# A change to a kernel

A Trainium2 kernel in raw Bass. Each change is traced through the code before it is run; then its result is given, and at the end why.

## The inputs

From the reference program:

~~~python
kernel_name = 'mk_gnn_ffn_d1_gnn_r64_172ed7'
~~~

The reference program's inputs, by name, type and shape:

~~~text
x: float32 [128, 768]
src: int32 [4096]
dst: int32 [4096]
L0_gnn_W1: float32 [768, 6144]
L0_gnn_a_src1: float32 [8, 768]
L0_gnn_a_dst1: float32 [8, 768]
L0_gnn_b1: float32 [6144]
L0_gnn_W2: float32 [6144, 768]
L0_gnn_a_src2: float32 [1, 768]
L0_gnn_a_dst2: float32 [1, 768]
L0_gnn_b2: float32 [768]
L0_ffn_Wg: float32 [768, 8]
L0_ffn_bg: float32 [8]
L0_ffn_W1: float32 [8, 768, 3072]
L0_ffn_b1: float32 [8, 3072]
L0_ffn_W2: float32 [8, 3072, 768]
L0_ffn_b2: float32 [8, 768]
L0_ffn_Wv: float32 [768]
L0_ffn_bv: float32 []
L0_ffn_Wm: float32 [768]
L0_ffn_bm: float32 []
L0_ffn_Wo: float32 [2, 768]
L0_ffn_bo: float32 [768]
L0_ffn_bk_scale: float32 []
~~~

## The kernel

This version passes the check below. Parts that the changes do not touch are left out, as marked.

~~~python
import concourse.bass as bass
from concourse import mybir
from contextlib import ExitStack
P = 128
N = 128
D = 768
HEADS = 8
EDGES = 4096
EXPERTS = 8
HID = 3072
KT = D // P
HB = D // 2
QU = HID // D
CAP = 64
ROUNDS = EXPERTS
SLOTS = 8
GRAINS = 4
POOL_GRAIN = 2
VECTOR_GRAINS = (0, 1, 3)
KEEP = 12
EPS = 1e-5
VMAX = 3.0
FCLAMP = 10.0
NEG = -1e30
FAR = 1e18
CL = 8
CH = N // CL
BACK = 32
CP = BACK + CH
CHUNK_SCALE = 2.3 ** -CL
GROUP = 4
SMALL = 10
GNN_HALVES = 2 * 2 * HEADS
ROUND_HALVES = 2 * 2 * QU
EARLY = 3
ATONCE = 6
UNITS = [("up", 0), ("up", 1), ("down", 0), ("up", 2), ("down", 1), ("up", 3), ("down", 2), ("down", 3)]
def gnn_moe_kernel(nc, x, src, dst, gw1, gas1, gad1, gb1, gw2, gas2, gad2, gb2,
                   wg, bg, w1, b1, w2, b2, wv, bv, wm, bm, wo, bo, bks, out):
    f32, f32r, bf16, i32 = mybir.dt.float32, mybir.dt.float32r, mybir.dt.bfloat16, mybir.dt.int32
    ALU, ACT = mybir.AluOpType, mybir.ActivationFunctionType
    AX = mybir.AxisListType.X
    V, S, G, T = nc.vector, nc.scalar, nc.gpsimd, nc.tensor
    ctx = ExitStack()
    with ctx:
        ctx.enter_context(nc.allow_non_contiguous_dma(reason="the gate's columns, 768 words each"))
        def sem(name):
            return ctx.enter_context(nc.semaphore(name))
        base = (nc.sbuf_base + 31) // 32 * 32
        ctx.enter_context(nc.sbuf_tensor("slab", [P, (nc.sbuf_usable_end - base - 64) // 4], f32))
        top = [base]
        def size(shape, dt):
            n = 2 if dt == bf16 else 4
            for s in shape[1:]:
                n *= s
            return (n + 31) // 32 * 32
        def place(name, shape, dt=f32):
            t = nc.alloc_sbuf_tensor_at(name, shape, dt, offset=top[0])
            top[0] += size(shape, dt)
            return t
        def region(tenants):
            first, end, got = top[0], top[0], []
            for tensors in tenants:
                top[0] = first
                got += [place(*t) for t in tensors]
                end = max(end, top[0])
            top[0] = end
            return got
# ... lines 69 to 88 left out
        att_rows, wo_rows, wv_rows = region([
            [("att_rows", [P, 2, 2, D])],
            [("wo_rows", [P, 2, D]), ("wv_rows", [P, D])]])
        att2_rows = place("att2_rows", [P, 2, D])
        bias_rows = place("bias_rows", [P, 2, D])
        x_sb = place("x_sb", [P, D])
        x1 = place("x1", [P, D])
# ... lines 96 to 112 left out
        later = place("later", [P, P])
        slot_no = place("slot_no", [P, 2, CAP])
        fold = place("fold", [P, CAP])
        ones = place("ones", [P, P])
# ... lines 117 to 119 left out
        gb1_T = place("gb1_T", [P, HEADS * KT])
        b1_rows = place("b1_rows", [96, 2, P])
        b1_T = place("b1_T", [P, EXPERTS + 1, QU * KT])
        b1_over = place("b1_over", [P, EXPERTS, QU * KT])
        b2_sb = place("b2_sb", [EXPERTS, D])
        gate_w = place("gate_w", [P, KT, EXPERTS + 1])
        gate_b = place("gate_b", [P, EXPERTS + 1])
        bv_c = place("bv_c", [P, 1])
        bk_c = place("bk_c", [P, 1])
        half_pow = place("half_pow", [P, 1])
        alpha = place("alpha", [P, 2, HEADS])
        alpha2 = place("alpha2", [P, 2, 1])
        small = place("small", [P, 64])
        e8 = place("e8", [P, EXPERTS])
        logit = place("logit", [P, EXPERTS + 1])
        prob = place("prob", [P, EXPERTS])
        hot_wide = place("hot_wide", [P, P])
        hot = hot_wide[:, 0:EXPERTS]
        best8 = place("best8", [P, EXPERTS])
        rank = place("rank", [P, EXPERTS + 2])
        over = place("over", [P, EXPERTS])
        route_f = place("route_f", [P, 2])
# ... lines 142 to 161 left out
        ps = ctx.enter_context(nc.psum_tensor("ps", [P, 8, 512], f32))
        def col(i, n=1):
            return small[:, i:i + n]
        SUM, MEAN, VAR, RSTD, MX, SS, RS = 0, 1, 2, 3, 4, 12, 20
        TOPP, VSUM, SCORE, VCOL, SMAX, IDX = 28, 29, 30, 32, 33, 34
        raw_in = [sem(f"raw_in{i}") for i in range(SLOTS)]
        used = sem("used")
        x_in, edges_in, small_in = sem("x_in"), sem("edges_in"), sem("small_in")
        early_in = sem("early_in")
        row_in = sem("row_in")
        spread = sem("spread")
# ... lines 173 to 188 left out
        onehot_ready, rank_done, hot_T_ready = sem("onehot_ready"), sem("rank_done"), sem("hot_T_ready")
        b2_ready = sem("b2_ready")
        route_ready, score_exp = sem("route_ready"), sem("score_exp")
        score_ready, score_turned, thr_ready, thr_done = (sem("score_ready"), sem("score_turned"),
                                                          sem("thr_ready"), sem("thr_done"))
        hi_ready, lo_ready, lo_pool = sem("hi_ready"), sem("lo_ready"), sem("lo_pool")
        upper_ready = sem("upper_ready")
        turned, biased_ready, gelu_done, hidden_ready = (sem("turned"), sem("biased_ready"),
                                                         sem("gelu_done"), sem("hidden_ready"))
        y_ready, scattered, ffn_added = sem("y_ready"), sem("scattered"), sem("ffn_added")
        place_ready, place_turned, place_T_ready = (sem("place_ready"), sem("place_turned"),
                                                    sem("place_T_ready"))
        gather_done, gathered_ready = sem("gather_done"), sem("gathered_ready")
        keep_ready = sem("keep_ready")
        last_dot, last_scaled, x1_done = sem("last_dot"), sem("last_scaled"), sem("x1_done")
        v_ready, v_turned = sem("v_ready"), sem("v_turned")
        cf_init, cf_ready, cf_moved = sem("cf_init"), sem("cf_ready"), sem("cf_moved")
        final_ready, out_done = sem("final_ready"), sem("out_done")
        def used_in(r, pos):
            return GRAINS * (2 * HEADS + 2 * QU * r + pos)
        def blocks(t):
            return t.rearrange("p (b c) -> p b c", b=2)
        block = ctx.enter_context(nc.Block())
        @block.sync
        def _(sp):
            def gnn_half(n):
                unit, half = n // 2, n % 2
                if unit < HEADS:
                    rows_ = gw1[half * 3 * P:(half + 1) * 3 * P, unit * D:(unit + 1) * D]
                else:
                    at = (unit - HEADS) * D + half * 3 * P
                    rows_ = gw2[at:at + 3 * P, :]
                return rows_.rearrange("(k p) c -> p k c", p=P)
            sp.dma_start(x_sb[:, :], x).then_inc(x_in, 16)
            for j, vectors in enumerate((gas1, gad1)):
                sp.dma_start(early_rows[0:1, :, j, :], vectors[0:EARLY, :].unsqueeze(0)).then_inc(early_in, 16)
            for n in range(GNN_HALVES):
                if n >= SLOTS:
                    sp.wait_ge(used, 2 * (n - SLOTS + 1))
                sp.dma_start(raw[:, n % SLOTS, :, :], gnn_half(n)).then_inc(raw_in[n % SLOTS], 16)
            def load_round(r, e, first=False):
                for i in range(ROUND_HALVES):
                    kind, q = UNITS[i // 2]
                    half = i % 2
                    if kind == "up":
                        view = w1[e, half * 3 * P:(half + 1) * 3 * P, q * D:(q + 1) * D]
                    else:
                        view = w2[e, q * D + half * 3 * P:q * D + (half + 1) * 3 * P, :]
                    if first and i < SLOTS:
                        sp.wait_ge(used, 2 * (GNN_HALVES + i - SLOTS + 1))
                    elif half == 0:
                        sp.wait_ge(lo_ready, 3 * (2 * QU * r + (i - SLOTS) // 2) + 2)
                    elif first:
                        sp.wait_ge(lo_ready, 3 * ((i - SLOTS) // 2) + 3)
                        sp.wait_ge(lo_pool, (i - SLOTS) // 2 + 1)
                    else:
                        sp.wait_ge(used, used_in(r, (i - SLOTS) // 2 + 1))
                    sp.dma_start(raw[:, i % SLOTS, :, :],
                                 view.rearrange("(k p) c -> p k c", p=P)).then_inc(raw_in[i % SLOTS], 16)
            load_round(0, 0, first=True)
            with sp.Fori(1, ROUNDS) as r:
                load_round(r, r)
            sp.wait_ge(route_ready, 1)
            rounds = sp.value_load(route[0:1, 0:1], min_val=ROUNDS, max_val=ROUNDS + 1)
            expert = sp.value_load(route[0:1, 1:2], min_val=0, max_val=EXPERTS - 1)
            with sp.If(rounds > ROUNDS):
                load_round(ROUNDS, expert)
            sp.end_ifs()
            sp.wait_ge(final_ready, 1)
            sp.dma_start(out, xc[:, :]).then_inc(out_done, 16)
            sp.wait_ge(out_done, 16)
        @block.gpsimd
        def _(pool):
# ... lines 262 to 264 left out
            def split_last(r, pos):
                slot = (2 * pos + 1) % SLOTS
                pool.wait_ge(hi_ready, GRAINS * (2 * QU * r + pos) + POOL_GRAIN + 1)
                G.tensor_tensor(wlo[:, POOL_GRAIN, :, :], raw[:, slot, :, 0:HB], whi[:, POOL_GRAIN, :, :].bitcast(f32),
                                ALU.subtract).then_inc(lo_pool, 1)
# ... lines 270 to 275 left out
            def fetch(i, landed):
                for j in range(2):
                    pool.dma_start(places[i][:, j, :], pairs[i][j]).then_inc(landed, 16)
# ... lines 279 to 284 left out
            for i in range(len(pairs)):
                if i >= EARLY:
                    pool.wait_ge(row_in, 32 * (max(i, HEADS - 1 if i >= ATONCE else ATONCE - 1) - EARLY + 1))
                if 2 <= i < HEADS:
                    pool.wait_ge(alpha_used, i - 1)
# ... lines 290 to 298 left out
                G.partition_broadcast(target.rearrange("p a c -> p (a c)"),
                                      places[i][:, 0:n, :].rearrange("p a c -> p (a c)")).then_inc(spread, 1)
                following = {EARLY: (ATONCE, ATONCE + 1), ATONCE: (HEADS,)}.get(i, (i + 1,) if i >= HEADS else ())
                for later_pair in following:
                    if later_pair < len(pairs):
                        pool.wait_ge(spread, i + 1)
                        fetch(later_pair, row_in)
            split_last(0, 0)
            pool.wait_ge(var_ready, 2)
            G.tensor_tensor(col(RSTD), col(VAR), half_pow[:, :], ALU.pow).then_inc(rstd_ready, 1)
            pool.wait_ge(spread, len(pairs))
            G.memset(cf_w[:, 0:2, :], 0.0).then_inc(cf_init, 1)
            G.memset(cf_s[:, 0, :], 0.0).then_inc(cf_init, 1)
# ... lines 312 to 319 left out
            def round_(r, first=0):
                for pos in range(first, 2 * QU):
                    split_last(r, pos)
# ... lines 323 to 327 left out
            pool.wait_ge(last_scaled, 1)
            G.tensor_tensor(x1[:, :], x1[:, :], ffn[:, :], ALU.add).then_inc(x1_done, 1)
        @block.scalar
        def _(act):
            act.dma_start(edges_i[:, 0, :], src.rearrange("(p j) -> p j", p=P)).then_inc(edges_in, 16)
            act.dma_start(edges_i[:, 1, :], dst.rearrange("(p j) -> p j", p=P)).then_inc(edges_in, 16)
            for target, view in (
                    (gb1_rows[:, :], gb1.rearrange("(j p) -> j p", p=P)),
# ... lines 336 to 343 left out
                    (bk_c[:, :], bks.to_broadcast([P, 1]))):
                act.dma_start(target, view).then_inc(small_in, 16)
            def take_xT(i):
                act.wait_ge(xT_done, 2 * i)
                S.copy(xT[:, 3:KT, :].rearrange("p k t -> p (k t)"), ps[:, 6, 0:HB]).then_inc(xT_second, 1)
            def split_high(r, pos, j):
                half, b = j // 2, j % 2
                slot = (2 * pos + half) % SLOTS
                if b == 0:
                    act.wait_ge(raw_in[slot], 16 * (GNN_HALVES // SLOTS + 2 * r + (2 * pos + half) // SLOTS + 1))
                S.copy(whi[:, j, :, :], raw[:, slot, :, b * HB:(b + 1) * HB]).then_inc(hi_ready, 1)
            def take_head(h):
                act.wait_ge(used, GRAINS * (h + 1))
                b = 2 * (h % 2)
                S.activation(blocks(h_sb[:, h, :]), ps[:, b:b + 2, 0:HB], ACT.Identity,
                             scale=col(RSTD)).then_inc(h_ready, 1)
            def exponents(a, n):
                act.wait_ge(att_shift, a + 1)
                S.activation(att_p[:, 0:n, :], att_e[:, 0:n, :], ACT.Exp).then_inc(att_exp, 1)
            def elu_exponent(k):
                act.wait_ge(elu_in, k + 1)
                S.activation(elu_e[:, k % 2, :, :], elu_e[:, k % 2, :, :], ACT.Exp).then_inc(elu_exp, 1)
            take_xT(1)
            act.wait_ge(rstd_ready, 1)
            for h in range(4):
                take_head(h)
            act.wait_ge(bias_done, 1)
            S.copy(gb1_T[:, :], ps[:, 4, 0:HEADS * KT])
            S.copy(b1_T[:, 0:EXPERTS, :].rearrange("p (g e) j -> p g (e j)", g=2),
# ... lines 373 to 383 left out
            for k in range(8, 16):
                elu_exponent(k)
            act.wait_ge(alpha_used, HEADS)
            act.wait_ge(agg_done, 2 * HEADS)
            for j in range(GRAINS):
                split_high(0, 0, j)
            act.wait_ge(used, GRAINS * 2 * HEADS)
            S.copy(blocks(h2_sb[:, :]), ps[:, 0:2, 0:HB]).then_inc(h2_ready, 1)
            act.wait_ge(att_shift, 3)
            S.activation(att_p[:, 0, :], att_e[:, 0, :], ACT.Exp, bias=col(MX)).then_inc(att_exp, 1)
            take_xT(2)
            act.wait_ge(gate_in, 1)
            S.activation(prob[:, :], prob[:, :], ACT.Exp)
            S.activation(col(SCORE), logit[:, EXPERTS:EXPERTS + 1], ACT.Exp, scale=-1.0).then_inc(gate_exp, 1)
            S.preload_act_table(ACT.Gelu_apprx_tanh)
            act.wait_ge(rank_done, 1)
            act.wait_ge(place_ready, 1)
            S.copy(place_T[:, :], ps[:, 7, 128:256]).then_inc(hot_T_ready, 1)
            def round_(r, first=False):
                def split_highs(pos, grains):
                    for j in grains:
                        act.wait_ge(used, used_in(r, pos - 1) + j + 1)
                        split_high(r, pos, j)
                def take_upper(q):
                    act.wait_ge(used, used_in(r, UNITS.index(("up", q)) + 1))
                    b = 2 * (q % 2)
                    S.copy(blocks(upper[:, q % 2, :]), ps[:, b:b + 2, 0:HB]).then_inc(upper_ready, 1)
                def gelu(q):
                    act.wait_ge(biased_ready, QU * r + q + 1)
                    S.activation(active[:, :, :], biased[:, :, :], ACT.Gelu_apprx_tanh).then_inc(gelu_done, 1)
                for pos, (kind, q) in enumerate(UNITS):
                    if kind == "up":
                        if first and q == 1:
                            split_highs(pos, range(2))
                            act.wait_ge(b2_ready, 1)
                            take_y(0)
                            split_highs(pos, range(2, GRAINS))
                        elif not (first and q == 0):
                            split_highs(pos, range(GRAINS))
                        if q == 0:
                            if not first:
                                take_y(r)
                        else:
                            take_upper(q - 1)
                    else:
                        split_highs(pos, range(2))
                        gelu(q)
                        split_highs(pos, range(2, 3))
                        if q == 0:
                            act.wait_ge(place_turned, r + 1)
                            S.copy(place_T[:, :], ps[:, 5, HB:512]).then_inc(place_T_ready, 1)
                        if q == QU - 2:
                            take_upper(QU - 1)
                        split_highs(pos, range(3, GRAINS))
            def take_y(n):
                act.wait_ge(used, used_in(n, 0))
                S.copy(blocks(y_sb[:, :]), ps[:, 6:8, 0:HB]).then_inc(y_ready, 1)
            round_(0, first=True)
            act.wait_ge(route_ready, 1)
            rounds = act.value_load(route[0:1, 0:1], min_val=ROUNDS, max_val=ROUNDS + 1)
            with act.Fori(1, rounds) as r:
                round_(r)
            take_y(rounds)
            act.wait_ge(last_dot, 1)
            S.activation(blocks(ffn[:, :]), ps[:, 4:6, 0:HB], ACT.Identity, scale=col(TOPP)).then_inc(last_scaled, 1)
        @block.vector
        def _(dve):
            steps = [0]
            def step(ins):
                steps[0] += 1
                ins.then_inc(dve_step, 1)
                dve.wait_ge(dve_step, steps[0])
            dve.wait_ge(iota_done, 2)
            V.tensor_copy(free_f[:, :], free_i[:, :])
            V.memset(ones[:, :], 1.0)
            V.memset(rank[:, EXPERTS + 1:EXPERTS + 2], 0.0)
            V.memset(hot_wide[:, EXPERTS:P], 0.0)
            step(V.tensor_copy(part_f[:, :], part_i[:, :]))
            V.tensor_scalar(later[:, :], free_f[:, :], part_f[:, :], None, ALU.is_gt)
            V.tensor_scalar(ident_b[:, :], free_f[:, :], part_f[:, :], None, ALU.is_equal)
            V.tensor_scalar(e8[:, :], free_f[:, 0:EXPERTS], -float(EXPERTS), None, ALU.add)
            for copy in range(2):
                V.tensor_scalar(slot_no[:, copy, :], free_f[:, 0:CAP], 1.0, None, ALU.add)
            step(V.tensor_scalar(ident[:, :], free_f[:, :], part_f[:, :], None, ALU.is_equal))
            V.tensor_tensor(fold[:, :], ident[:, 0:CAP], ident[:, CAP:2 * CAP], ALU.add).then_inc(consts, 1)
            def normalise(source, i):
                step(V.tensor_scalar(col(MEAN), col(SUM), 1.0 / D, None, ALU.mult))
                V.tensor_scalar(xc[:, :], source[:, :], col(MEAN), None, ALU.subtract).then_inc(xc_ready, 1)
                dve.wait_ge(xc_ready, i)
                step(V.tensor_tensor_reduce(out=xn[:, :], in0=xc[:, :], in1=xc[:, :], scale=1.0, scalar=0.0,
                                            op0=ALU.mult, op1=ALU.add, accum_out=col(SS)))
                V.tensor_scalar(col(VAR), col(SS), 1.0 / D, EPS, ALU.mult, ALU.add).then_inc(var_ready, 1)
            def take_xT(i):
                dve.wait_ge(xT_done, 2 * i - 1)
                V.tensor_copy(xT[:, 0:3, :].rearrange("p k t -> p (k t)"), ps[:, 5, 0:HB]).then_inc(xT_first, 1)
            dve.wait_ge(x_in, 16)
            step(V.reduce_sum(col(SUM), x_sb[:, :], AX))
# ... lines 481 to 484 left out
            def hot_edges(c):
                if c:
                    dve.wait_ge(hot_used, c)
                for j, target in ((0, src_hot), (1, dst_hot)):
                    last = V.tensor_tensor(target[:, :, :], free_f[:, :].unsqueeze(1).to_broadcast([P, 8, P]),
                                           edges_f[:, j, 8 * c:8 * c + 8].unsqueeze(2).to_broadcast([P, 8, P]),
                                           ALU.is_equal)
                last.then_inc(hot_ready, 1)
            def take_counts():
                dve.wait_ge(hot_used, 4)
                V.tensor_copy(counts[:, :], ps[:, 7, 0:P])
                step(V.tensor_scalar(mask_bias[:, :], ps[:, 7, 0:P], 0.0, NEG, ALU.is_equal, ALU.mult))
            def head_alpha(h):
                dve.wait_ge(h_ready, h + 1)
                dve.wait_ge(spread, h + 1)
                for j in range(2):
                    dot = V.tensor_tensor_reduce(out=xc[:, :], in0=h_sb[:, h, :], in1=att_rows[:, h % 2, j, :],
                                                 scale=1.0, scalar=0.0, op0=ALU.mult, op1=ALU.add,
                                                 accum_out=alpha[:, j, h:h + 1])
                    if j == 0:
                        step(dot)
                dot.then_inc(alpha_used, 1)
                dve.wait_ge(alpha_used, h + 1)
            def attention(a, n, dst_alpha, turned_at):
                R = ps[:, 4, 0:n * P].rearrange("p (h s) -> p h s", h=n)
# ... lines 510 to 523 left out
                V.tensor_copy(att_T[:, 0:n, :].rearrange("p h s -> p (h s)"), turned_at).then_inc(att_ready, 1)
            def split_low(r, pos, j):
                half, b = j // 2, j % 2
                slot = (2 * pos + half) % SLOTS
                dve.wait_ge(hi_ready, GRAINS * (2 * QU * r + pos) + j + 1)
                V.tensor_tensor(wlo[:, j, :, :], raw[:, slot, :, b * HB:(b + 1) * HB],
                                whi[:, j, :, :].bitcast(f32), ALU.subtract).then_inc(lo_ready, 1)
            def elu(k):
                shape = [P, 3, P]
                y, e = elu_y[:, k % 2, :, :], elu_e[:, k % 2, :, :]
                dve.wait_ge(agg_done, k + 1)
                if k >= 2:
                    dve.wait_ge(elu_ready, k - 1)
                step(V.tensor_tensor(y, ps[:, 5 + k % 2, 0:HB].rearrange("p (j t) -> p j t", j=3),
                                     gb1_T[:, 3 * k:3 * k + 3].unsqueeze(2).to_broadcast(shape), ALU.add))
                V.tensor_scalar(e, y, 0.0, None, ALU.min).then_inc(elu_in, 1)
                step(V.tensor_scalar(y, y, 0.0, None, ALU.max))
                if k % 8:
                    elu_out(k - 1)
            def elu_out(k):
                dve.wait_ge(elu_exp, k + 1)
                V.scalar_tensor_tensor(out=eluT[:, 3 * k:3 * k + 3, :], in0=elu_e[:, k % 2, :, :], scalar=-1.0,
                                       in1=elu_y[:, k % 2, :, :], op0=ALU.add, op1=ALU.add).then_inc(elu_ready, 1)
# ... lines 547 to 585 left out
            elu_out(7)
            dve.wait_ge(spread, HEADS + 2)
            V.tensor_tensor(x1[:, :], x_sb[:, :], bias_rows[:, 0, :], ALU.add)
            attention(1, GROUP, alpha[:, 1, GROUP:2 * GROUP], ps[:, 4, 0:512])
# ... lines 590 to 594 left out
            dve.wait_ge(h2_ready, 1)
            dve.wait_ge(spread, HEADS + 1)
            for j in range(2):
                dot = V.tensor_tensor_reduce(out=xc[:, :], in0=h2_sb[:, :],
# ... lines 599 to 632 left out
            step(V.tensor_reduce(col(IDX), best8[:, :], AX, ALU.min))
            V.tensor_scalar(hot, e8[:, :], col(IDX), None, ALU.is_equal).then_inc(onehot_ready, 1)
            V.tensor_scalar(prob[:, :], logit[:, 0:EXPERTS], col(SMAX), None, ALU.subtract).then_inc(gate_in, 1)
            dve.wait_ge(rank_done, 1)
# ... lines 637 to 639 left out
            V.tensor_scalar(place_now[:, :], slot_no[:, :, :].rearrange("p a j -> p (a j)"), rank[:, 0:1],
                            None, ALU.is_equal).then_inc(place_ready, 1)
            dve.wait_ge(place_ready, 1)
            V.reduce_sum(route_f[:, 0:1], over[:, :], AX)
            step(V.tensor_tensor_reduce(out=best8[:, :], in0=over[:, :], in1=free_f[:, 0:EXPERTS], scale=1.0,
# ... lines 645 to 651 left out
            V.reciprocal(col(TOPP), col(SS))
            def take_gathered(r_done, bank):
                dve.wait_ge(gather_done, r_done)
                view = ps[:, bank, 0:HB].rearrange("p (k j) -> p k j", k=KT)
                V.tensor_copy(gathered[:, :, 0:CAP], view).then_inc(gathered_ready, 1)
                dve.wait_ge(gathered_ready, 2 * r_done - 1)
                V.tensor_tensor(gathered[:, :, CAP:P], view, gathered[:, :, 0:CAP].bitcast(f32),
                                ALU.subtract).then_inc(gathered_ready, 1)
            take_gathered(1, 5)
            dve.wait_ge(score_turned, 1)
            step(V.tensor_copy(score_row[:, 0, :], ps[0:1, 4, 0:P]))
            step(V.max(top16[:, 0:8], score_row[:, 0, :]))
            step(V.match_replace(out=score_row[:, 1, :], in_to_replace=top16[:, 0:8],
                                 in_values=score_row[:, 0, :], imm_value=-1.0))
            V.max(top16[:, 8:16], score_row[:, 1, :]).then_inc(thr_ready, 1)
            def take_threshold():
                dve.wait_ge(thr_done, 1)
                V.tensor_scalar(keep[:, :], col(SCORE), ps[:, 4, P:P + 1], None, ALU.is_ge).then_inc(keep_ready, 1)
            def prepare_end():
                dve.wait_ge(keep_ready, 1)
                V.tensor_scalar(own_step[:, :], step_mask[:, :], keep[:, :], None, ALU.mult)
                step(V.tensor_tensor_reduce(out=best8[:, :], in0=over[:, :], in1=rank[:, 0:EXPERTS], scale=1.0,
                                            scalar=0.0, op0=ALU.mult, op1=ALU.add, accum_out=rank[:, 8:9]))
                step(V.tensor_scalar(rank[:, 8:9], rank[:, 8:9], -float(CAP), None, ALU.add))
                step(V.tensor_tensor(b1_over[:, :, :], b1_T[:, 0:EXPERTS, :],
                                     over[:, :].unsqueeze(2).to_broadcast([P, EXPERTS, QU * KT]), ALU.mult))
                step(V.reduce_sum(b1_T[:, EXPERTS, :], b1_over[:, :, :].rearrange("p e j -> p j e"), AX))
            def scale_rows():
                dve.wait_ge(small_in, 16 * SMALL)
                dve.wait_ge(spread, HEADS + 3)
                V.tensor_scalar(wo_rows[:, 0, :], wo_rows[:, 0, :], bk_c[:, :], None, ALU.mult)
                V.tensor_scalar(wo_rows[:, 1, :], wo_rows[:, 1, :], bk_c[:, :], -1.0, ALU.mult, ALU.mult)
                V.scalar_tensor_tensor(out=x1[:, :], in0=bias_rows[:, 1, :], scalar=bk_c[:, :], in1=x1[:, :],
                                       op0=ALU.mult, op1=ALU.add)
            def add_ffn(n):
                dve.wait_ge(scattered, n)
                dve.wait_ge(ffn_added, n)
                V.tensor_tensor(blocks(ffn[:, :]), ps[:, 4:6, 0:HB], blocks(ffn[:, :]),
                                ALU.add).then_inc(ffn_added, 1)
            def round_(r, first=False):
                def add_bias(q):
                    dve.wait_ge(turned, QU * r + q + 1)
                    V.tensor_tensor(biased[:, :, :], ps[:, 4, 0:HB].rearrange("p (k j) -> p k j", k=KT),
                                    b1_T[:, bass.ds(r, 1), q * KT:(q + 1) * KT].rearrange("p o k -> p (o k)")
                                    .unsqueeze(2).to_broadcast([P, KT, CAP]),
                                    ALU.add).then_inc(biased_ready, 1)
                def split_hidden(q):
                    dve.wait_ge(gelu_done, QU * r + q + 1)
                    V.tensor_copy(hidden[:, q % 2, :, 0:CAP], active[:, :, :]).then_inc(hidden_ready, 1)
                    dve.wait_ge(hidden_ready, 2 * (QU * r + q) + 1)
                    V.tensor_tensor(hidden[:, q % 2, :, CAP:P], active[:, :, :],
                                    hidden[:, q % 2, :, 0:CAP].bitcast(f32), ALU.subtract).then_inc(hidden_ready, 1)
                for pos, (kind, q) in enumerate(UNITS):
                    g0, g1, g3 = VECTOR_GRAINS
                    if kind == "up":
                        if first and q == 0:
                            continue
                        split_low(r, pos, g0)
                        if first and q == 1:
                            take_threshold()
                        if q == 1 and not first:
                            add_ffn(r + 1)
                        split_low(r, pos, g1)
                        if q == 1 and first:
                            add_ffn(1)
                        split_low(r, pos, g3)
                        if q == 2:
                            dve.wait_ge(place_turned, r + 1)
                            V.tensor_scalar(place_now[:, :], slot_no[:, :, :].rearrange("p a j -> p (a j)"),
                                            rank[:, bass.ds(r + 1, 1)], None, ALU.is_equal).then_inc(place_ready, 1)
                    else:
                        split_low(r, pos, g0)
                        add_bias(q)
                        split_low(r, pos, g1)
                        split_hidden(q)
                        split_low(r, pos, g3)
                        if q == QU - 2:
                            take_gathered(r + 2, 5)
                        if first and q == 2:
                            prepare_end()
                        if first and q == 3:
                            scale_rows()
            V.memset(ffn[:, :], 0.0).then_inc(ffn_added, 1)
            round_(0, first=True)
            dve.wait_ge(route_ready, 1)
            rounds = dve.value_load(route[0:1, 0:1], min_val=ROUNDS, max_val=ROUNDS + 1)
            with dve.Fori(1, rounds) as r:
                round_(r)
            dve.wait_ge(spread, HEADS + 4)
            dve.wait_ge(ffn_added, rounds + 1)
            V.tensor_tensor_reduce(out=xc[:, :], in0=ffn[:, :], in1=wv_rows[:, :], scale=1.0, scalar=0.0,
                                   op0=ALU.mult, op1=ALU.add, accum_out=col(VSUM))
            step(V.scalar_tensor_tensor(out=x1[:, :], in0=ffn[:, :], scalar=col(TOPP), in1=x1[:, :], op0=ALU.mult,
                                        op1=ALU.add))
            dve.wait_ge(scattered, rounds + 1)
            V.tensor_tensor_reduce(out=blocks(xc[:, :]), in0=ps[:, 4:6, 0:HB], in1=blocks(wv_rows[:, :]), scale=1.0,
                                   scalar=0.0, op0=ALU.mult, op1=ALU.add, accum_out=col(VCOL)).then_inc(last_dot, 1)
            dve.wait_ge(last_dot, 1)
            step(V.tensor_tensor(col(VCOL), col(VCOL), col(VSUM), ALU.add))
            step(V.scalar_tensor_tensor(out=col(VCOL), in0=col(VCOL), scalar=col(TOPP), in1=bv_c[:, :], op0=ALU.mult,
                                        op1=ALU.add))
            step(V.tensor_scalar(col(VCOL), col(VCOL), VMAX, -VMAX, ALU.min, ALU.max))
# ... lines 754 to 799 left out
            step(V.reciprocal(cf_e[:, :], cf_e[:, :]))
            V.tensor_tensor(cf_g[:, :, :], cf_c[:, :, :], cf_e[:, :].unsqueeze(2).to_broadcast([CH, CL, 2]),
                            ALU.mult).then_inc(cf_ready, 1)
            dve.wait_ge(cf_moved, 4)
            step(V.tensor_tensor(cf_f[:, :, :], ps[:, 7, 0:2 * CL].rearrange("p (j c) -> p j c", j=CL),
                                 own_step[:, :].unsqueeze(2).to_broadcast([P, CL, 2]), ALU.mult))
            step(V.reduce_sum(feats[:, :], cf_f[:, :, :].rearrange("p j c -> p c j"), AX))
            step(V.tensor_scalar(feats[:, :], feats[:, :], FCLAMP, -FCLAMP, ALU.min, ALU.max))
            dve.wait_ge(x1_done, 1)
            step(V.scalar_tensor_tensor(out=x1[:, :], in0=wo_rows[:, 0, :], scalar=feats[:, 0:1], in1=x1[:, :],
                                        op0=ALU.mult, op1=ALU.add))
            V.scalar_tensor_tensor(out=xc[:, :], in0=wo_rows[:, 1, :], scalar=feats[:, 1:2], in1=x1[:, :],
                                   op0=ALU.mult, op1=ALU.add).then_inc(final_ready, 1)
        @block.tensor
        def _(pe):
            def turn_x(i):
                pe.wait_ge(xc_ready, i)
                for half in range(2):
                    for k in range(3):
                        c = (3 * half + k) * P
                        last = T.transpose(ps[:, 5 + half, k * P:(k + 1) * P], xc[:, c:c + P], ident[:, :])
                    last.then_inc(xT_done, 1)
            pe.wait_ge(consts, 1)
            turn_x(1)
            def raw_ready(n):
                pe.wait_ge(raw_in[n % SLOTS], 16 * (n // SLOTS + 1))
            def head_up(h, halves=(0, 1)):
                if h >= 2 and 0 in halves:
                    pe.wait_ge(h_ready, h - 1)
                for half in halves:
# ... lines 830 to 839 left out
            def scores(a, n, source):
                if a:
                    pe.wait_ge(att_ready, a)
                for h in range(n):
                    last = T.matmul(ps[:, 4, h * P:(h + 1) * P], source(h).to_broadcast([P, P]), ident[:, :],
                                    start=True, stop=True)
                last.then_inc(att_scores, 1)
            def turn_weights(a, n, first):
                pe.wait_ge(att_prob, a + 1)
                for h in range(n):
                    last = T.transpose(ps[:, 4, first + h * P:first + (h + 1) * P], att_p[:, h, :], ident[:, :])
                last.then_inc(att_turned, 1)
            def aggregate(k):
                h = k // 2
                pe.wait_ge(att_ready, h // GROUP + 1)
                if k >= 2:
                    pe.wait_ge(elu_in, k - 1)
                for j in range(3):
                    c = (3 * (k % 2) + j) * P
                    last = T.matmul(ps[:, 5 + k % 2, j * P:(j + 1) * P], h_sb[:, h, c:c + P],
                                    att_T[:, h % GROUP, :], start=True, stop=True)
                last.then_inc(agg_done, 1)
            def head_down(h, halves=(0, 1)):
                for half in halves:
                    pe.wait_ge(elu_ready, 2 * h + half + 1)
                    n = 2 * (HEADS + h) + half
                    raw_ready(n)
                    for k in range(3):
                        for b in range(2):
                            last = T.matmul(ps[:, b, 0:HB], eluT[:, KT * h + 3 * half + k, :],
                                            raw[:, n % SLOTS, k, b * HB:(b + 1) * HB],
                                            start=(h == 0 and half == 0 and k == 0),
                                            stop=(h == HEADS - 1 and half == 1 and k == 2))
                    last.then_inc(used, 2)
            def turn_biases():
                pe.wait_ge(small_in, 16 * SMALL)
                T.transpose(ps[:, 4, 0:HEADS * KT], gb1_rows[:, :], ident[0:HEADS * KT, 0:HEADS * KT])
                for g in range(2):
                    last = T.transpose(ps[:, 4, 192 + 96 * g:288 + 96 * g], b1_rows[:, g, :], ident[0:96, 0:96])
                last.then_inc(bias_done, 1)
            def count_edges(c):
                pe.wait_ge(hot_ready, c + 1)
                for j in range(8):
                    last = T.matmul(ps[:, 7, 0:P], dst_hot[:, j, :], src_hot[:, j, :],
                                    start=(c == 0 and j == 0), stop=False)
                if c == 3:
                    last = T.matmul(ps[:, 7, 0:P], ident_b[:, :], ident_b[:, :], start=False, stop=True)
                last.then_inc(hot_used, 1)
# ... lines 888 to 956 left out
            def gather(bank):
                for k in range(KT):
                    last = T.matmul(ps[:, bank, k * CAP:(k + 1) * CAP], xn[:, k * P:(k + 1) * P],
                                    place_now[:, 0:CAP], start=True, stop=True)
                last.then_inc(gather_done, 1)
            pe.wait_ge(xn_ready, 1)
            pe.wait_ge(place_ready, 1)
            gather(5)
            pe.wait_ge(score_ready, 1)
            T.matmul(ps[0:1, 4, 0:P], col(SCORE), ident[:, :], start=True, stop=True).then_inc(score_turned, 1)
            def threshold():
                pe.wait_ge(thr_ready, 1)
                T.matmul(ps[:, 4, P:P + 1], ones[0:1, :], top16[0:1, KEEP - 1:KEEP], start=True,
                         stop=True).then_inc(thr_done, 1)
            def first_y():
                pe.wait_ge(hot_T_ready, 1)
                for b in range(2):
                    last = T.matmul(ps[:, 6 + b, 0:HB], ident[0:EXPERTS, :], b2_sb[:, b * HB:(b + 1) * HB],
                                    start=True, stop=True)
                last.then_inc(b2_ready, 1)
            def round_(r, first=False):
                unit0 = 2 * QU * r
                def stream(pos, stationary, bank, first, last_, grains=range(GRAINS)):
                    for j in grains:
                        half, b = j // 2, j % 2
                        if j == POOL_GRAIN:
                            pe.wait_ge(lo_pool, unit0 + pos + 1)
                        else:
                            pe.wait_ge(lo_ready, 3 * (unit0 + pos) + VECTOR_GRAINS.index(j) + 1)
                        for k in range(3):
                            for part in (whi, wlo):
                                last = T.matmul(ps[:, bank + b, 0:HB], stationary[:, 3 * half + k, :],
                                                part[:, j, k, :],
                                                start=(first and half == 0 and k == 0 and part is whi),
                                                stop=(last_ and half == 1 and k == 2 and part is wlo))
                        last.then_inc(used, 1)
                def turn_upper(q):
                    pe.wait_ge(upper_ready, QU * r + q + 1)
                    for k in range(KT):
                        last = T.matmul(ps[:, 4, k * CAP:(k + 1) * CAP], upper[:, q % 2, k * P:(k + 1) * P],
                                        fold[:, :], start=True, stop=True)
                    last.then_inc(turned, 1)
                def up(q, grains):
                    stream(UNITS.index(("up", q)), gathered, 2 * (q % 2), True, True, grains)
                def down(q, grains):
                    if 0 in grains:
                        pe.wait_ge(hidden_ready, 2 * (QU * r + q + 1))
                    stream(UNITS.index(("down", q)), hidden[:, q % 2, :, :], 6, q == 0, q == QU - 1, grains)
                pe.wait_ge(gathered_ready, 2 * r + 2)
                up(0, range(GRAINS))
                if first:
                    threshold()
                    first_y()
                    up(1, range(2))
                    pe.wait_ge(keep_ready, 1)
                    scatter(0)
                    up(1, range(2, 3))
                else:
                    scatter(r)
                    up(1, range(3))
                pe.wait_ge(ffn_added, r + 2)
                T.transpose(ps[:, 5, HB:512], place_now[:, :], ident[:, :]).then_inc(place_turned, 1)
                turn_upper(0)
                up(1, range(3, GRAINS))
                down(0, range(GRAINS))
                up(2, range(2))
                turn_upper(1)
                up(2, range(2, GRAINS))
                down(1, range(GRAINS))
                up(3, range(2))
                turn_upper(2)
                up(3, range(2, GRAINS))
                pe.wait_ge(place_ready, r + 2)
                pe.wait_ge(place_T_ready, r + 1)
                gather(5)
                down(2, range(2))
                turn_upper(3)
                down(2, range(2, GRAINS))
                down(3, range(GRAINS))
            def scatter(n):
                pe.wait_ge(y_ready, n + 1)
                for b in range(2):
                    last = T.matmul(ps[:, 4 + b, 0:HB], place_T[:, :], y_sb[:, b * HB:(b + 1) * HB],
                                    start=True, stop=True)
                last.then_inc(scattered, 1)
            round_(0, first=True)
            pe.wait_ge(route_ready, 1)
            rounds = pe.value_load(route[0:1, 0:1], min_val=ROUNDS, max_val=ROUNDS + 1)
            with pe.Fori(1, rounds) as r:
                round_(r)
            scatter(rounds)
            pe.wait_ge(v_ready, 1)
            T.matmul(ps[0:CP, 7, 0:CL], to_forward[:, :], v_steps[:, :], start=True, stop=False)
            T.matmul(ps[0:CP, 7, 0:CL], to_back[:, :], v_steps[:, ::-1], start=False, stop=True).then_inc(v_turned, 1)
            pe.wait_ge(cf_ready, 1)
            T.matmul(ps[0:2, 7, 0:16 * CH], direction[:, :], cf_m[:, :, :].rearrange("p c m -> p (c m)"),
                     start=True, stop=True).then_inc(cf_moved, 1)
            pe.wait_ge(cf_ready, 2)
            T.matmul(ps[0:CP, 7, 0:4 * CH], to_chunks[:, :], cf_s[:, :, :].rearrange("p c m -> p (c m)"),
                     start=True, stop=True).then_inc(cf_moved, 1)
# ... lines 1057 to 1064 left out
_SHAPES = {
# ... lines 1066 to 1073 left out
def kernel(**inputs):
# ... lines 1075 to 1080 left out
    for name, shape in _SHAPES.items():
        a = _np.ascontiguousarray(inputs[name]).reshape(shape)
        arrays[f"in_{name}"] = a
        args.append(nc.dram_tensor(f"in_{name}", shape, _mybir.dt.from_np(a.dtype), kind="ExternalInput").ap())
    out = nc.dram_tensor("out", (N, D), _mybir.dt.float32, kind="ExternalOutput").ap()
# ... lines 1086 to 1089 left out
~~~

## The check

Each version is built for the chip and then run in the instruction-level simulator with its race detector on. The run must end, and the outputs must be finite and agree with the reference within bounds. A version can fail by a data race, a semaphore race, a deadlock, NaN or inf, wrong values, a read of memory that it has not written, or a refusal by the build. The simulator fills memory that was never written with NaN and refuses most reads of bytes that still belong to an earlier tile. The race detector takes semaphore waits and drains, with what follows from them, as order. Queue order serves between TensorE's matmuls and transposes, except in the row-tile case below; on another engine it does not order a compute instruction's write after an earlier compute instruction's read, whatever the distance. It also counts as data races, when nothing orders them, two engines on one PSUM bank and 32-partition quadrant, reads included; two matmuls from different row tiles of one tiling mode into one bank and quadrant; and two Pool instructions in which different Q7 cores both read or both write the same 16 partitions, the cores being counted from each operand's start partition. A wait on an engine's compute instruction covers its earlier compute instructions. Most reads of SBUF or PSUM bytes last written under another tensor's name are refused, padding included.

## Change 1, to the kernel above

~~~diff
--- before.py
+++ after.py
@@ -126,6 +126,7 @@
         gate_b = place("gate_b", [P, EXPERTS + 1])
         bv_c = place("bv_c", [P, 1])
         bk_c = place("bk_c", [P, 1])
+        minus_bk = place("minus_bk", [P, 1])
         half_pow = place("half_pow", [P, 1])
         alpha = place("alpha", [P, 2, HEADS])
         alpha2 = place("alpha2", [P, 2, 1])
@@ -199,7 +200,7 @@
         place_ready, place_turned, place_T_ready = (sem("place_ready"), sem("place_turned"),
                                                     sem("place_T_ready"))
         gather_done, gathered_ready = sem("gather_done"), sem("gathered_ready")
-        keep_ready = sem("keep_ready")
+        keep_ready, minus_ready, wo_scaled = sem("keep_ready"), sem("minus_ready"), sem("wo_scaled")
         last_dot, last_scaled, x1_done = sem("last_dot"), sem("last_scaled"), sem("x1_done")
         v_ready, v_turned = sem("v_ready"), sem("v_turned")
         cf_init, cf_ready, cf_moved = sem("cf_init"), sem("cf_ready"), sem("cf_moved")
@@ -412,29 +413,23 @@
                     act.wait_ge(biased_ready, QU * r + q + 1)
                     S.activation(active[:, :, :], biased[:, :, :], ACT.Gelu_apprx_tanh).then_inc(gelu_done, 1)
                 for pos, (kind, q) in enumerate(UNITS):
-                    if kind == "up":
-                        if first and q == 1:
-                            split_highs(pos, range(2))
-                            act.wait_ge(b2_ready, 1)
-                            take_y(0)
-                            split_highs(pos, range(2, GRAINS))
-                        elif not (first and q == 0):
-                            split_highs(pos, range(GRAINS))
-                        if q == 0:
-                            if not first:
-                                take_y(r)
-                        else:
-                            take_upper(q - 1)
-                    else:
-                        split_highs(pos, range(2))
-                        gelu(q)
-                        split_highs(pos, range(2, 3))
-                        if q == 0:
-                            act.wait_ge(place_turned, r + 1)
-                            S.copy(place_T[:, :], ps[:, 5, HB:512]).then_inc(place_T_ready, 1)
-                        if q == QU - 2:
-                            take_upper(QU - 1)
-                        split_highs(pos, range(3, GRAINS))
+                    if first and pos == 0:
+                        continue
+                    split_highs(pos, range(1))
+                    if pos >= 2 and UNITS[pos - 2][0] == "up":
+                        gelu(UNITS[pos - 2][1])
+                    split_highs(pos, range(1, 3))
+                    if pos == 0:
+                        take_y(r)
+                    elif UNITS[pos - 1][0] == "up":
+                        take_upper(UNITS[pos - 1][1])
+                    split_highs(pos, range(3, GRAINS))
+                    if first and pos == 1:
+                        act.wait_ge(b2_ready, 1)
+                        take_y(0)
+                    if pos == 2:
+                        act.wait_ge(place_turned, r + 1)
+                        S.copy(place_T[:, :], ps[:, 5, HB:512]).then_inc(place_T_ready, 1)
             def take_y(n):
                 act.wait_ge(used, used_in(n, 0))
                 S.copy(blocks(y_sb[:, :]), ps[:, 6:8, 0:HB]).then_inc(y_ready, 1)
@@ -446,6 +441,10 @@
             take_y(rounds)
             act.wait_ge(last_dot, 1)
             S.activation(blocks(ffn[:, :]), ps[:, 4:6, 0:HB], ACT.Identity, scale=col(TOPP)).then_inc(last_scaled, 1)
+            act.wait_ge(spread, HEADS + 3)
+            act.wait_ge(minus_ready, 1)
+            S.activation(wo_rows[:, 0, :], wo_rows[:, 0, :], ACT.Identity, scale=bk_c[:, :])
+            S.activation(wo_rows[:, 1, :], wo_rows[:, 1, :], ACT.Identity, scale=minus_bk[:, :]).then_inc(wo_scaled, 1)
         @block.vector
         def _(dve):
             steps = [0]
@@ -668,7 +667,9 @@
                 dve.wait_ge(thr_done, 1)
                 V.tensor_scalar(keep[:, :], col(SCORE), ps[:, 4, P:P + 1], None, ALU.is_ge).then_inc(keep_ready, 1)
             def prepare_end():
+                dve.wait_ge(small_in, 16 * SMALL)
                 dve.wait_ge(keep_ready, 1)
+                V.tensor_scalar(minus_bk[:, :], bk_c[:, :], -1.0, None, ALU.mult).then_inc(minus_ready, 1)
                 V.tensor_scalar(own_step[:, :], step_mask[:, :], keep[:, :], None, ALU.mult)
                 step(V.tensor_tensor_reduce(out=best8[:, :], in0=over[:, :], in1=rank[:, 0:EXPERTS], scale=1.0,
                                             scalar=0.0, op0=ALU.mult, op1=ALU.add, accum_out=rank[:, 8:9]))
@@ -676,13 +677,6 @@
                 step(V.tensor_tensor(b1_over[:, :, :], b1_T[:, 0:EXPERTS, :],
                                      over[:, :].unsqueeze(2).to_broadcast([P, EXPERTS, QU * KT]), ALU.mult))
                 step(V.reduce_sum(b1_T[:, EXPERTS, :], b1_over[:, :, :].rearrange("p e j -> p j e"), AX))
-            def scale_rows():
-                dve.wait_ge(small_in, 16 * SMALL)
-                dve.wait_ge(spread, HEADS + 3)
-                V.tensor_scalar(wo_rows[:, 0, :], wo_rows[:, 0, :], bk_c[:, :], None, ALU.mult)
-                V.tensor_scalar(wo_rows[:, 1, :], wo_rows[:, 1, :], bk_c[:, :], -1.0, ALU.mult, ALU.mult)
-                V.scalar_tensor_tensor(out=x1[:, :], in0=bias_rows[:, 1, :], scalar=bk_c[:, :], in1=x1[:, :],
-                                       op0=ALU.mult, op1=ALU.add)
             def add_ffn(n):
                 dve.wait_ge(scattered, n)
                 dve.wait_ge(ffn_added, n)
@@ -701,36 +695,29 @@
                     dve.wait_ge(hidden_ready, 2 * (QU * r + q) + 1)
                     V.tensor_tensor(hidden[:, q % 2, :, CAP:P], active[:, :, :],
                                     hidden[:, q % 2, :, 0:CAP].bitcast(f32), ALU.subtract).then_inc(hidden_ready, 1)
-                for pos, (kind, q) in enumerate(UNITS):
-                    g0, g1, g3 = VECTOR_GRAINS
-                    if kind == "up":
-                        if first and q == 0:
-                            continue
-                        split_low(r, pos, g0)
-                        if first and q == 1:
-                            take_threshold()
-                        if q == 1 and not first:
-                            add_ffn(r + 1)
-                        split_low(r, pos, g1)
-                        if q == 1 and first:
-                            add_ffn(1)
-                        split_low(r, pos, g3)
-                        if q == 2:
-                            dve.wait_ge(place_turned, r + 1)
-                            V.tensor_scalar(place_now[:, :], slot_no[:, :, :].rearrange("p a j -> p (a j)"),
-                                            rank[:, bass.ds(r + 1, 1)], None, ALU.is_equal).then_inc(place_ready, 1)
-                    else:
-                        split_low(r, pos, g0)
-                        add_bias(q)
-                        split_low(r, pos, g1)
-                        split_hidden(q)
-                        split_low(r, pos, g3)
-                        if q == QU - 2:
-                            take_gathered(r + 2, 5)
-                        if first and q == 2:
-                            prepare_end()
-                        if first and q == 3:
-                            scale_rows()
+                g0, g1, g3 = VECTOR_GRAINS
+                for pos in range(2 * QU):
+                    if first and pos == 0:
+                        continue
+                    split_low(r, pos, g0)
+                    if first and pos == 1:
+                        take_threshold()
+                    if pos >= 2 and UNITS[pos - 2][0] == "up":
+                        split_hidden(UNITS[pos - 2][1])
+                    split_low(r, pos, g1)
+                    split_low(r, pos, g3)
+                    if pos == (1 if first else 0):
+                        add_ffn(r + 1)
+                    if pos >= 1 and UNITS[pos - 1][0] == "up":
+                        add_bias(UNITS[pos - 1][1])
+                    if pos == 3:
+                        dve.wait_ge(place_turned, r + 1)
+                        V.tensor_scalar(place_now[:, :], slot_no[:, :, :].rearrange("p a j -> p (a j)"),
+                                        rank[:, bass.ds(r + 1, 1)], None, ALU.is_equal).then_inc(place_ready, 1)
+                    if first and pos == 5:
+                        prepare_end()
+                    if pos == 2 * QU - 1:
+                        take_gathered(r + 2, 5)
             V.memset(ffn[:, :], 0.0).then_inc(ffn_added, 1)
             round_(0, first=True)
             dve.wait_ge(route_ready, 1)
@@ -741,6 +728,9 @@
             dve.wait_ge(ffn_added, rounds + 1)
             V.tensor_tensor_reduce(out=xc[:, :], in0=ffn[:, :], in1=wv_rows[:, :], scale=1.0, scalar=0.0,
                                    op0=ALU.mult, op1=ALU.add, accum_out=col(VSUM))
+            dve.wait_ge(small_in, 16 * SMALL)
+            step(V.scalar_tensor_tensor(out=x1[:, :], in0=bias_rows[:, 1, :], scalar=bk_c[:, :], in1=x1[:, :],
+                                        op0=ALU.mult, op1=ALU.add))
             step(V.scalar_tensor_tensor(out=x1[:, :], in0=ffn[:, :], scalar=col(TOPP), in1=x1[:, :], op0=ALU.mult,
                                         op1=ALU.add))
             dve.wait_ge(scattered, rounds + 1)
@@ -806,6 +796,7 @@
             step(V.reduce_sum(feats[:, :], cf_f[:, :, :].rearrange("p j c -> p c j"), AX))
             step(V.tensor_scalar(feats[:, :], feats[:, :], FCLAMP, -FCLAMP, ALU.min, ALU.max))
             dve.wait_ge(x1_done, 1)
+            dve.wait_ge(wo_scaled, 1)
             step(V.scalar_tensor_tensor(out=x1[:, :], in0=wo_rows[:, 0, :], scalar=feats[:, 0:1], in1=x1[:, :],
                                         op0=ALU.mult, op1=ALU.add))
             V.scalar_tensor_tensor(out=xc[:, :], in0=wo_rows[:, 1, :], scalar=feats[:, 1:2], in1=x1[:, :],
@@ -1003,8 +994,8 @@
                         pe.wait_ge(hidden_ready, 2 * (QU * r + q + 1))
                     stream(UNITS.index(("down", q)), hidden[:, q % 2, :, :], 6, q == 0, q == QU - 1, grains)
                 pe.wait_ge(gathered_ready, 2 * r + 2)
-                up(0, range(GRAINS))
                 if first:
+                    up(0, range(GRAINS))
                     threshold()
                     first_y()
                     up(1, range(2))
@@ -1012,26 +1003,28 @@
                     scatter(0)
                     up(1, range(2, 3))
                 else:
+                    up(0, range(2))
                     scatter(r)
-                    up(1, range(3))
+                    up(0, range(2, GRAINS))
+                    up(1, range(1))
                 pe.wait_ge(ffn_added, r + 2)
                 T.transpose(ps[:, 5, HB:512], place_now[:, :], ident[:, :]).then_inc(place_turned, 1)
                 turn_upper(0)
-                up(1, range(3, GRAINS))
-                down(0, range(GRAINS))
-                up(2, range(2))
+                up(1, range(3 if first else 1, GRAINS))
+                down(0, range(1))
                 turn_upper(1)
-                up(2, range(2, GRAINS))
-                down(1, range(GRAINS))
-                up(3, range(2))
+                down(0, range(1, GRAINS))
+                up(2, range(GRAINS))
+                down(1, range(1))
                 turn_upper(2)
-                up(3, range(2, GRAINS))
+                down(1, range(1, GRAINS))
+                up(3, range(GRAINS))
                 pe.wait_ge(place_ready, r + 2)
                 pe.wait_ge(place_T_ready, r + 1)
                 gather(5)
-                down(2, range(2))
+                down(2, range(1))
                 turn_upper(3)
-                down(2, range(2, GRAINS))
+                down(2, range(1, GRAINS))
                 down(3, range(GRAINS))
             def scatter(n):
                 pe.wait_ge(y_ready, n + 1)
~~~

### Trace

1. The hunks, in order.
- `minus_bk` [P,1]: 4 bytes per partition, padded to 32.
- New semaphores `minus_ready`, `wo_scaled`.
- ScalarE `round_`: the order of split_highs, gelu, take_upper, take_y and the place_T copy (banks 0–3, 5, 6, 7).
- ScalarE tail: two activations scale `wo_rows` in place.
- `prepare_end`: waits for small_in and writes `minus_bk`. `scale_rows` is removed.
- VectorE `round_`: split_hidden, add_bias, add_ffn, prepare_end and take_gathered move (banks 4, 5).
- VectorE tail: the bias term is added to `x1`; a wait for `wo_scaled` is added.
- TensorE `round_`: scatter, turn_upper and the grain groups move.

2. Unit positions are 0 up0, 1 up1, 2 down0, 3 up2, 4 down1, 5 up3, 6 down2, 7 down3. On ScalarE, gelu(0..3) now falls at pos 2, 3, 5, 7, and take_upper(0..3) at pos 1, 2, 4, 6. On VectorE, split_hidden(0..3) is at 2, 3, 5, 7 and add_bias(0..3) at 1, 2, 4, 6. Each runs four times per round, so the counts `QU * r + q + 1` keep their meaning.

3. Does round 0 hang at pos 1? ScalarE does hi(1,0..2), then take_upper(0) on used_in(0,1), then hi(1,3), b2_ready and take_y(0). TensorE runs up(0), threshold, first_y and up(1) grains 0–1, then waits for keep_ready. VectorE gives keep_ready after lo(1,0). scatter(0) needs y_ready 1, and ScalarE needs only up(0) and first_y for that. VectorE then passes lo(1,3), and add_ffn(1) waits for scattered 1. It raises ffn_added to 2, which TensorE awaits as `r + 2`. turn_upper(0) has upper_ready 1, and add_bias(0) follows. No cycle.

4. Does a middle round hang, say r = 3? ScalarE at pos 0 does hi 0..2, then take_y(3) on used_in(3,0), the end of round 2. TensorE does up(0) grains 0–1, then scatter(3) on y_ready 4. VectorE does lo(0,0), lo(0,1), lo(0,3), then add_ffn(4) on scattered 4, raising ffn_added to 5. TensorE's up(0) grains 2–3 need nothing behind add_ffn. up(1) grain 0 needs lo(1,0), after add_ffn, and scatter is already issued. It closes.

5. The down units: down(0) grain 0 needs hidden(0), which needs gelu(0) after hi(2,0), which needs up(1) grain 0 used. turn_upper(1) follows it; take_upper(1) waits for used_in(r,2), already reached. VectorE's lo(2,1) stands before add_bias(1), so down(0) grains 1–3 are fed. The same holds at pos 3 to 5. At pos 7, gelu(3) needs add_bias(3) at pos 6, whose turn_upper(3) follows down(2) grain 0. No hang.

6. Are `biased`, `active`, `hidden` and `upper` overwritten early? add_bias(1) stands after split_hidden(0), which waited for gelu 0. gelu(1) waits for biased_ready from add_bias(1), which covers the earlier read of `active`. split_hidden(2) writes hidden[0]; its chain runs through turned(2), issued after down(0). take_upper(2) waits for used_in(r,4), past turn_upper(0). The odd buffers match. All ordered.

7. Banks 0–3: up(2) follows turn_upper(0), which waited for upper_ready from the copy of banks 0–1; up(3) follows turn_upper(1). Banks 6–7: down(0) follows scatter(r), which waited for y_ready. Bank 4: turn_upper(q) follows down(q-1) grain 0, whose hidden_ready wait covers add_bias(q-1). The next scatter follows down(3), which waited for hidden(3). These close.

8. Bank 5 inside a round: scatter(r) comes after `pe.wait_ge(gathered_ready, 2 * r + 2)`, the transpose after ffn_added, and gather(5) after place_T_ready. The place_T copy at pos 2 reads after place_turned. All ordered.

9. Bank 5 after the last round: `take_gathered(r + 2, 5)` moved from the end of pos 6 to the end of pos 7. With rounds = 8 the last loop trip is r = 7. TensorE issues gather(5), raising gather_done to 9, and VectorE reads `ps[:, 5, 0:HB]` twice, raising gathered_ready to 17 and 18. No next round_ exists to wait for 18. After the loop TensorE goes straight to `scatter(rounds)`, whose only wait is `pe.wait_ge(y_ready, n + 1)` = 9, and it writes `ps[:, 4 + b, 0:HB]`, bank 5 for b = 1, the same columns.

10. Does y_ready 9 cover those reads indirectly? It comes from take_y(8) on ScalarE, which waits for used_in(8,0), the end of down(3). down(3) waits for lo_ready up to 3·(56+7)+3 = 192, signalled by split_low(7,3). In VectorE's order split_low(7,3) precedes take_gathered, so that wait covers nothing after it. ScalarE's last wait on VectorE is biased_ready from add_bias(3) at pos 6, earlier still. The down(3) wait on hidden_ready is for split_hidden(3), also before take_gathered. lo_pool derives from hi_ready. route_ready was met before the loop. No path remains.

11. Did the old order supply one? There take_gathered stood after split_low(6,3) and before split_low(7,0). The lo_ready waits of down(3) therefore covered both reads. The move removes that cover. The Trainium skill's PSUM page says that a TensorE write and a VectorE read on one bank and quadrant collide unless a semaphore keeps them apart. Here both sides use all four quadrants and the same bytes. With rounds = 9 the loop ends at r = 8 and the gap is the same.

12. `wo_rows`: ScalarE waits for spread ≥ 11, the old threshold, and for minus_ready. The VectorE instruction behind minus_ready follows its wait small_in ≥ 160, so `bk_c` is landed for ScalarE as well. `minus_bk` is written before its first read. The final VectorE reads wait for wo_scaled. The [P,1] scales are legal for activation.

13. `x1`: the bias term is a stepped instruction before the next read and write of `x1`. Pool's addition waits for last_scaled, behind last_dot, behind those steps. `bias_rows` landed long before. The sum is unchanged.

14. prepare_end at pos 5 of round 0 writes rank[:, 8:9], first needed at r = 7, and b1_T[:, 8], first needed in round 8. The raw loads wait for lo_ready, lo_pool and used with unchanged unit order, so no reload overtakes a read. The region total cannot be formed from the printed lines; growth is 32 bytes.

15. One fault stands: the last take_gathered reads of bank 5 against the second matmul of scatter(rounds). In time VectorE would probably finish first, since scatter also waits for the last grain and the y copy, so values, NaN and a hang are unlikely. The missing order does not depend on the schedule, and a detector that goes by waits and drains should report it. Forecast: a data race in PSUM bank 5 after the round loop.

Verdict before the run: it fails with a data race (chance of passing: 5 in 100).

### Result

The version failed with a data race.

~~~text
PsumBankConflict: PSUM bank conflict (core 0): PE WRITE(ps) and the earlier DVE READ(ps) both use PSUM bank 5, partitions 0-31, and nothing orders them: the earlier instruction is DVE instruction #541 and engine PE is only synchronized with DVE instructions through #539.
Prior Instruction I-1873 : DVE TensorTensor wait:S[gathered_ready]>=R[DVE_tmp_1870] out=[dt.float32r@gathered_57_set+64:[[768, 128], [128, 6], [1, 64]]] in=[dt.float32@ps_set+2560:[[4096, 128], [1, 384]], dt.float32@gathered_57_set:[[768, 128], [128, 6], [1, 64]]] op=AluOpType.subtract  update:S[gathered_ready]++1
Current Instruction I-3157 :  PE Matmult out=[dt.float32@ps_set+2560:[[4096, 128], [1, 384]]] in=[dt.float32@y_sb_62_set+384:[[768, 128], [1, 384]], dt.float32@place_T_65_set:[[128, 128], [1, 128]]] start_tensor_calc=True stop_tensor_calc=True tile_size=(128, 128) tile_position=(0, 0)  update:S[scattered]++1
~~~

## Trying a fix

Steps 9 to 11 already found this: PE I-3157 is `scatter(rounds)` writing bank 5, and I-1873, DVE #541, is `take_gathered`'s subtract. PE is ordered only through #539. It must wait for the last `gathered_ready` increment, number 2 · rounds + 2.

~~~diff
--- before.py
+++ after.py
@@ -1038,4 +1038,5 @@
             with pe.Fori(1, rounds) as r:
                 round_(r)
+            pe.wait_ge(gathered_ready, 2 * rounds + 2)
             scatter(rounds)
             pe.wait_ge(v_ready, 1)
~~~

The first `take_gathered` and one per round give 2 · (rounds + 1) increments, so the count is reached in both cases, 18 for 8 rounds and 20 for 9. VectorE needs only `gather_done` there, which TensorE has already raised, so no cycle forms. Rounds inside the loop already begin with the same wait. The remaining risk is a second fault in the reordered tail, such as `wo_rows`, hidden until now; the printed waits appear to cover it. Chance of passing: 90 in 100.

The patched version passed the check.

The run confirms that the added wait closes the bank 5 conflict and that no further fault was behind it in the simulator; the patched version was not run on a chip. It cures the fault and keeps every move of the change. It gives up only the overlap of the last `take_gathered` with `scatter(rounds)`, bank 4 included. The forecast's "needs only `gather_done`" omits VectorE's own `dve.wait_ge(gathered_ready, 2 * r_done - 1)`, which is harmless.

## Why change 1 failed

The deciding rule is in the message and in the Trainium skill's PSUM page: two engines on one bank and quadrant need a semaphore between them. Before the change, the `lo_ready` waits of down(3) covered the reads, because pos 7 came after them. A collision on the chip would raise an error and spoil reads. Whether these accesses would meet is not run; the rest of down(3) and the y copy likely give VectorE time to finish.

The trace in hindsight. The forecast was right. Steps 9 and 10 decided it: they pick out the last reads before `scatter(rounds)` and follow the waits they name back to a point before them. Their counts recount, and step 11 names the lost cover correctly.

The patched version keeps all the other moves, so its pass agrees with steps 3 to 8 and 12 to 14 on hangs, buffers, `wo_rows` and `x1` in the simulator, though no run tested any of those hunks alone. Step 13's remark that `bias_rows` landed long before rests on the printed `dve.wait_ge(spread, HEADS + 2)`, which it did not quote. Step 15's timing estimate is a guess, not run.

To carry over. When a PSUM read is moved later in an engine's round, check the code after the loop too: the next writer there may have been ordered only by a later signal of that engine that now comes before the read.
